# A change to a kernel

A Trainium2 kernel in raw Bass. Each change is traced through the code before it is run; then its result is given, and at the end why.

## The inputs

From the reference program:

~~~python
kernel_name = 'mk_perceiver_d1_seqx_r8_b7f3fa'
~~~

The reference program's inputs, by name, type and shape:

~~~text
x: float32 [16, 64, 128]
ctx_1024: float32 [16, 1601, 128]
L0_xattn_Wq: float32 [128, 128]
L0_xattn_bq: float32 [128]
L0_xattn_Wk: float32 [128, 128]
L0_xattn_bk: float32 [128]
L0_xattn_Wv: float32 [128, 128]
L0_xattn_bv: float32 [128]
L0_xattn_Wo: float32 [128, 128]
L0_xattn_bo: float32 [128]
L0_attn_ln1_w: float32 [128]
L0_attn_ln1_b: float32 [128]
L0_attn_ln2_w: float32 [128]
L0_attn_ln2_b: float32 [128]
L0_attn_in_proj_w: float32 [644, 128]
L0_attn_conv_w: float32 [384, 4]
L0_attn_conv_b: float32 [384]
L0_attn_dt_bias: float32 [4]
L0_attn_A_log: float32 [4]
L0_attn_D_param: float32 [4]
L0_attn_norm_w: float32 [256]
L0_attn_out_proj_w: float32 [128, 256]
L0_attn_fc_w: float32 [512, 128]
L0_attn_fc_b: float32 [512]
L0_attn_proj_w: float32 [128, 512]
L0_attn_proj_b: float32 [128]
L0_ffn_centroid: float32 [8, 128]
L0_ffn_Wg: float32 [8, 128, 342]
L0_ffn_bg: float32 [8, 342]
L0_ffn_W1: float32 [8, 128, 342]
L0_ffn_b1: float32 [8, 342]
L0_ffn_W2: float32 [8, 342, 128]
L0_ffn_b2: float32 [8, 128]
~~~

## The kernel

This version passes the check below. Parts that the changes do not touch are left out, as marked.

~~~python
from contextlib import ExitStack
import concourse.bass as bass
from concourse import mybir
ALU = mybir.AluOpType
ACT = mybir.ActivationFunctionType
AX = mybir.AxisListType
F32 = mybir.dt.float32
BF16 = mybir.dt.bfloat16
P = 128
B, LQ, LK = 16, 64, 1601
H, HD = 16, 8
T = B * LQ
NT = T // P
EPS = 1e-5
G = 4
GH = H // G
PAIR = 2 * HD
TERM = 3 * PAIR
HALVES = (0, 64)
NK = (LK + P - 1) // P
CH = 401
LKP = NK * P
LKS = 1632
VW, VH = GH * HD + 2, GH - 1
# ... lines 25 to 31 stand in the diff
K2_UNITS = (7, 10)
V_BK, V_BQ, V_LN1W, V_LN1B, V_LN2W, V_LN2B = 0, 1, 5, 6, 7, 8
V_CW, V_CB, V_D, V_NW, V_FCB = 9, 21, 24, 26, 28
V_BQL = 32
NV = 36
R_BV, R_BO, R_PB, R_ALOG, R_DTB = 0, 128, 256, 384, 388
NR = 392
MH = 4
E, NH, HT = 8, 3, 114
# ... lines 41 to 55 left out
def tail_at(i, k):
    at = NK * (i - B + 2) + k - TAIL
    found = [("w", p, 0) for p in range(3) if at == 5 * p + 5]
    found += [("s", p, 0) for p in range(3) if at == 5 * p]
    return found + [("o", p, 0) for p in range(3) if at == 5 * p + 4]
TOKENS = (0, P, 512, T)
# ... lines 62 to 88 left out
EMPTIED = {what: emptied(what) for what in ring_order()}
HOLDERS = ring_order()
def attention(nc, A, keep):
    with ExitStack() as ctx:
        def sb(name, shape, dt=F32):
            return ctx.enter_context(nc.sbuf_tensor(name, shape, dt))
# ... lines 95 to 173 left out
        s_laid = sem("s_laid")
# ... lines 175 to 181 left out
        def is_empty(e, what):
            act_did, count = EMPTIED[what]
            e.wait_ge(s_by_act if act_did else s_by_dve, count)
# ... lines 185 to 195 left out
        def _(sp):
# ... lines 197 to 201 left out
            def load_later():
# ... lines 203 to 205 left out
                sp.dma_start(keep.rows[:], A["rows"].to_broadcast([P, NR])).then_inc(s_later, 16)
# ... lines 207 to 212 left out
            def load(i, b):
# ... lines 214 to 217 left out
                for r in range(4):
                    at_step(i, C_STEP + r)
                    rows = slice(32 * r, 32 * r + 32)
                    sp.dma_start(ctx_in[rows, b % 2, :], A["ctx"][rows, b, :]).then_inc(s_ctx[b % 2], 16)
            def stack(i, b):
# ... lines 223 to 229 left out
                for t in range(2):
                    if t:
                        at_step(i, H_STEP)
                    for half in HALVES:
                        at = half + PAIR * t
                        sp.dma_start(k_stack[at:at + PAIR, n, :, :], k_hi[half:half + 64, :]).then_inc(done, 16)
# ... lines 236 to 240 left out
                for half in HALVES:
                    at = half + PAIR * 2
                    sp.dma_start(k_stack[at:at + PAIR, n, :, :], k_lo[half:half + 64, :]).then_inc(done, 16)
# ... lines 244 to 257 left out
            for i in range(-2, B):
# ... lines 259 to 266 left out
                if i == B - 4:
                    load_experts(0)
                    load_experts(1)
                    sp.dma_start(sel_in, A["sel"].rearrange("k h c -> k (h c)")).then_inc(s_selin, 16)
# ... lines 271 to 277 left out
        def _(pool):
# ... lines 279 to 281 left out
            pool.tensor_tensor(wkv_hi[:], wkv[:], one[:].unsqueeze(2).to_broadcast([P, 2, P]),
                               ALU.mult).then_inc(s_wsplit, 1)
            pool.wait_ge(s_wsplit, 1)
            pool.tensor_tensor(wkv_lo[:], wkv[:], wkv_hi[:], ALU.subtract).then_inc(s_wsplit, 1)
            def split(b):
# ... lines 287 to 290 left out
                pool.tensor_tensor(ctx_hi[:, n, 0:LK], ctx_in[:, n, :], one[:].to_broadcast([P, LK]),
                                   ALU.mult).then_inc(s_splithi, 1)
# ... lines 293 to 295 left out
            def split_keys(b):
                is_empty(pool, ("k", b, 1))
                pool.wait_ge(*stacks_of(b - 1))
                pool.tensor_tensor(k_hi[:, 0:LK], k_full[:, 0:LK], one[:].to_broadcast([P, LK]),
                                   ALU.mult).then_inc(s_khi, 1)
                pool.wait_ge(s_khi, b)
                pool.tensor_tensor(k_lo[:, 0:LK], k_full[:, 0:LK], k_hi[:, 0:LK], ALU.subtract).then_inc(s_klo, 1)
            def lay_queries(b):
# ... lines 304 to 307 left out
                for r in range(2):
                    pool.tensor_scalar(q_cur[:, b % NQ, :, r, :], q_terms[:, :, LQ * b:LQ * b + LQ],
                                       keep.marks[:, r:r + 1], None, ALU.mult).then_inc(s_qcur, 1)
# ... lines 311 to 325 left out
            def split_experts(m):
                pool.wait_ge(s_stage[m % 2], 16 * (m // 2 + 1))
                got = ctx_in[:, m % 2, 0:4 * NH * HT]
                hi = keep.w_hi[:, 2 * m:2 * m + 2].rearrange("p e g c -> p (e g c)")
                lo = keep.w_lo[:, 2 * m:2 * m + 2].rearrange("p e g c -> p (e g c)")
                pool.tensor_tensor(hi, got, one[:].to_broadcast([P, 4 * NH * HT]), ALU.mult).then_inc(s_expert, 1)
                pool.wait_ge(s_expert, 2 * m + 1)
                pool.tensor_tensor(lo, got, hi, ALU.subtract).then_inc(s_expert, 1)
            split_experts(0)
            split_experts(1)
            pool.wait_ge(s_later, 7 * 16)
# ... lines 337 to 343 stand in the diff
            pool.wait_ge(s_selin, 16)
            pool.tensor_copy(keep.sel[:].rearrange("k h c -> k (h c)"), sel_in).then_inc(s_laid, 1)
            pool.tensor_copy(keep.ident_bf[:], keep.ident[:]).then_inc(s_laid, 1)
            split_experts(2)
            split_experts(3)
        @block.tensor
        def _(pe):
            def product3(out, lhs_hi, lhs_lo, rhs_hi, rhs_lo):
# ... lines 352 to 354 left out
            def turn_x(part):
                w, first = half_free(pe, ("x", part, 0)), TOKENS[part]
                for t in range(first // P, TOKENS[part + 1] // P):
                    pe.wait_ge(s_xn, t + 1)
                    last = pe.transpose(wide[:, w, t * P - first:t * P - first + P], xn[:, t, :], keep.ident[:])
                last.then_inc(s_wide, 1)
            def queries(part, pair):
                w, toks = half_free(pe, ("q", part, pair)), slice(TOKENS[part], TOKENS[part + 1])
                is_empty(pe, ("x", part, 0))
                for j in range(2 if part else G):
                    at = 512 * j if part else P * j
                    last = pe.matmul(wide[:, w, at:at + toks.stop - toks.start], wq[:, 2 * pair + j, :],
                                     xnT[:, toks], start=True, stop=True)
                last.then_inc(s_wide, 1)
            def keys(b, half):
# ... lines 370 to 374 left out
                for c in range(2):
                    at = CH * (2 * half + c)
                    last = product3(wide[:, w, 512 * c:512 * c + CH], wkv_hi[:, 0, :], wkv_lo[:, 0, :],
                                    ctx_hi[:, n, at:at + CH], ctx_lo[:, n, at:at + CH])
                last.then_inc(s_wide, 1)
            def vals(b, half):
                n, w = b % 2, half_free(pe, ("v", b, half))
                for k in range(7 * half, 7 + 6 * half):
                    at = P * (k - 7 * half)
                    ks = slice(k * P, k * P + P)
                    last = product3(wide[:, w, at:at + P], ctx_hi[:, n, ks], ctx_lo[:, n, ks],
                                    wkv_hi[:, 1, :], wkv_lo[:, 1, :])
                last.then_inc(s_wide, 1)
            def maxima(b, u):
# ... lines 389 to 393 left out
                at = min(CH * part, LK - CH)
# ... lines 395 to 403 left out
            def turn_sums(p):
                w = half_free(pe, ("s", p, 0))
                pe.wait_ge(s_sums, 4 * p + 4)
                for t in range(2):
                    for j in range(GH):
                        at = P * (GH * t + j)
# ... lines 410 to 509 left out
        def _(act):
# ... lines 511 to 513 left out
            for half, there in enumerate((s_head, s_ctx[0])):
                ks = slice(2 * CH * half, min(2 * CH * half + 2 * CH, LK))
                act.wait_ge(there, 16)
                nc.scalar.copy(ctx_hi[:, 0, ks], ctx_in[:, 0, ks]).then_inc(s_first, 1)
            def first_keys(half):
                w = filled(act, ("k", 0, half))
                nc.scalar.activation(k_hi[:, 2 * CH * half:2 * CH * half + 2 * CH].rearrange("p (c k) -> p c k", c=2),
                                     wide[:, w, :].rearrange("p (c k) -> p c k", c=2)[:, :, 0:CH], ACT.Identity,
                                     bias=keep.vecs[:, V_BK:V_BK + 1]).then_inc(s_khi0, 1)
            def normalise(t):
                nc.scalar.activation(xn[:, t, :], keep.x[:, t, :], ACT.Identity, bias=shift_x[:, t:t + 1],
                                     scale=rstd[:, t:t + 1]).then_inc(s_xn, 1)
            def turned(part):
                w, toks = filled(act, ("x", part, 0)), slice(TOKENS[part], TOKENS[part + 1])
                nc.scalar.copy(xnT[:, toks], wide[:, w, 0:toks.stop - toks.start]).then_inc(s_by_act, 1)
            def query_high(part, pair):
# ... lines 530 to 533 left out
                for j in range(2 if part else G):
                    g, at = 2 * pair + j, 512 * j if part else P * j
                    last = nc.scalar.activation(q_high[:, n % 2, at:at + m], wide[:, w, at:at + m], ACT.Identity,
                                                bias=keep.vecs[:, V_BQL + g:V_BQL + g + 1],
                                                scale=keep.marks[:, M_LOW:M_LOW + 1])
# ... lines 539 to 543 left out
            nc.scalar.activation(rstd[:], rstd[:], ACT.Sqrt).then_inc(s_sqrt, 1)
# ... lines 545 to 556 left out
            def keys_out(b, half):
# ... lines 558 to 561 left out
                nc.scalar.activation(k_full[:, 2 * CH * half:2 * CH * half + 2 * CH].rearrange(
                    "p (c k) -> p c k", c=2), src, ACT.Identity,
                    bias=keep.vecs[:, V_BK:V_BK + 1]).then_inc(s_by_act, 1)
# ... lines 565 to 571 left out
            def sums_out(b):
                act.wait_ge(s_pv, NK * (b + 1))
                nc.scalar.copy(keep.sums[:, :, b * LQ:b * LQ + LQ],
                               sums[:, 0:GH * LQ].rearrange("p (j q) -> p j q", j=GH)).then_inc(s_sums, 1)
# ... lines 576 to 586 left out
            for i in range(B):
                for k in range(NK):
                    m, step = keys_of(k), NK * i + k
                    for p in range(2):
# ... lines 591 to 593 left out
                        nc.scalar.activation(
                            probs[0:m, step % NPROB, :].rearrange("r (g p c) -> r p g c", g=G, p=2)[:, p],
                            score[0:m, (2 * step + p) % NSCORE, :].rearrange("r (g c) -> r g c", g=G), ACT.Exp,
                            scale=HD ** -0.5).then_inc(s_exp, 1)
# ... lines 598 to 603 left out
        def _(dve):
            dve.memset(values[:].rearrange("p n k (g c) -> p (n k g) c", c=VW)[:, :, 0:VW:VW - 1],
                       1.0).then_inc(s_init, 1)
            for buf in (ctx_hi, ctx_lo):
                dve.memset(buf[:, :, LK:LKP], 0.0).then_inc(s_init, 1)
            for buf in (k_hi, k_lo):
                dve.memset(buf[:, LK:LKS], 0.0).then_inc(s_init, 1)
# ... lines 611 to 624 left out
            dve.tensor_scalar(rstd[:], mean_var[:, :, 1], EPS, None, ALU.add).then_inc(s_stat, 1)
# ... lines 626 to 628 left out
            dve.scalar_tensor_tensor(out=shift_x[:], in0=mean_var[:, :, 0], scalar=-1.0, in1=rstd[:],
                                     op0=ALU.mult, op1=ALU.mult).then_inc(s_norm, 1)
            dve.wait_ge(s_const, 16 * 5)
            dve.wait_ge(s_init, 6)
            for half in range(2):
# ... lines 634 to 636 left out
                dve.scalar_tensor_tensor(
# ... lines 638 to 640 left out
                    op0=ALU.add, op1=ALU.subtract).then_inc(s_klo0, 1)
                dve.wait_ge(s_klo0, half + 1)
                dve.sem_inc(s_by_dve, 1)
            for n, (_, part, pair) in enumerate(Q_ORDER):
                w, toks = filled(dve, ("q", part, pair)), slice(TOKENS[part], TOKENS[part + 1])
                dve.wait_ge(s_qhigh, n + 1)
                for j in range(2 if part else G):
                    g, at, m = 2 * pair + j, 512 * j if part else P * j, toks.stop - toks.start
# ... lines 649 to 673 left out
            def shifts(b):
# ... lines 675 to 679 left out
                dve.scalar_tensor_tensor(out=shift[:, :], in0=shift_hi[:, :],
                                         scalar=keep.marks[0:16, M_SIGN:M_SIGN + 1], in1=wide[0:16, w, 0:P],
                                         op0=ALU.mult, op1=ALU.add).then_inc(s_shift, 1)
# ... lines 683 to 685 left out
            def count(ins):
                small[0] += 1
                ins.then_inc(s_small, 1)
            def settle():
                dve.wait_ge(s_small, small[0])
            def divide(p):
# ... lines 692 to 702 left out
                for j in range(GH):
                    at = 1 + HD * j - 2 * (j // VH)
# ... lines 705 to 708 left out
                dve.tensor_tensor(o_tok[:, both, :], o_tok[:, both, :],
                                  keep.rows[:, R_BV:R_BV + P].unsqueeze(1).to_broadcast([P, 2, P]),
                                  ALU.add).then_inc(s_otok, 1)
# ... lines 712 to 770 left out
def mamba_mlp(nc, A, keep):
    with ExitStack() as ctx:
        def sb(name, shape, dt=F32):
            return ctx.enter_context(nc.sbuf_tensor(name, shape, dt))
# ... lines 775 to 778 left out
        rows, vecs, ident = keep.rows, keep.vecs, keep.ident
# ... lines 780 to 789 left out
        xbc = sb("xbc", [P, 4, T])
        zg = sb("zg", [P, 2, T])
        dt_x = sb("dt_x", [P, NT, MH])
        dt_a = sb("dt_a", [P, NT, MH])
        dt_e = sb("dt_e", [P, NT, MH])
        dt_u = sb("dt_u", [P, NT, MH])
        dt_l = sb("dt_l", [P, NT, MH])
        dt_m = sb("dt_m", [P, NT, MH])
        dt = sb("dt", [P, NT, MH])
        decay = sb("decay", [P, NT, MH])
        a_exp = sb("a_exp", [P, MH])
        sel, ident_bf, delta, wout_n = keep.sel, keep.ident_bf, keep.delta, keep.wout
# ... lines 802 to 810 stand in the diff
        ones = sb("ones", [P, 1])
        dtx = keep.sums[:, 0:2, :].rearrange("p c (t k) -> p (c t) k", k=2 * P)
        y_sq = keep.sums[:, 2:4, :]
        hid = conv
# ... lines 815 to 821 stand in the diff
        def tok(t):
            return slice(t * P, t * P + P)
        def half(h):
            return slice(512 * h, 512 * h + 512)
        def bank(n):
            return ps[:, n // 2, half(n % 2)] if n < 6 else pt[:, n - 6, :]
        MM_BANK = ((2, 3, 4), (5, 0, 1))
        Z_BANK = ((4, 7), (6, 5))
# ... lines 830 to 835 stand in the diff
            sp.dma_start(keep.bgu[:], A["bgu"]).then_inc(s["w"], 16)
            sp.dma_start(keep.b2[:], A["b2"]).then_inc(s["w"], 16)
            sp.dma_start(keep.cent[:], A["cent"]).then_inc(s["w"], 16)
            sp.wait_ge(s["w"], 64)
        @block.gpsimd
        def _(pool):
            for t in range(NT):
# ... lines 843 to 859 stand in the diff
                for k in range(2):
                    for j in range(GH):
                        last = pe.transpose(bank(2 + k)[:, tok(j)], keep.sums[:, j, tok(6 + k)], ident[:])
                last.then_inc(s["turn"], 1)
            def turn_tokens():
                pe.wait_ge(s["o"], 1)
                for k in range(2):
                    last = pe.transpose(bank(6)[:, tok(k)], o_tok[:, k, :], ident[:])
                last.then_inc(s["ot"], 1)
            def project_tokens():
                pe.wait_ge(s["otc"], 1)
                for k in range(2):
                    last = pe.matmul(bank(7)[:, tok(k)], oT[:, k, :], keep.wo[:], start=True, stop=True)
                last.then_inc(s["att"], 1)
            def turn_v(n, h, b):
                for t in range(4 * h, 4 * h + 4):
                    pe.wait_ge(s["ln"], n * NT + t + 1)
                    last = pe.transpose(bank(b)[:, tok(t % 4)], v[:, t, :], ident[:])
                last.then_inc(s["vt"], 1)
            def project_x(h, c):
                pe.matmul(bank(MM_BANK[h][c]), keep.win[:, 256 + P * c:256 + P * c + P], vT[:, half(h)],
# ... lines 881 to 891 left out
            for t in range(NT):
                last = pe.matmul(bank(6)[:, MH * t:MH * t + MH], vT[:, tok(t)], keep.win[:, 640:644],
# ... lines 894 to 897 left out
            for h in range(2):
                for c in range(2):
                    if c == 0:
                        pe.wait_ge(*((s["conv"], 3), (s["dts"], 2))[h])
                    elif h:
                        pe.wait_ge(s["conv"], 4)
                    pe.matmul(bank(Z_BANK[h][c]), keep.win[:, P * c:P * c + P], vT[:, half(h)],
                              start=True, stop=True).then_inc(s["zin"], 1)
            def spread(c):
                if c == 1:
                    pe.wait_ge(s["conv"], 6)
                if c >= 2:
# ... lines 910 to 917 stand in the diff
                    pe.wait_ge(s["dtx"], t - 1)
                for c in range(2):
                    last = pe.transpose(pt[:, t % 2, P * c:P * c + P], xbc[:, c, tok(t)], ident[:])
                last.then_inc(s["xt"], 1)
            pe.wait_ge(s["dp"], 3)
            for t in range(NT):
                last = pe.matmul(ps[0:3 * MH, 1, tok(t)], decay_parts[:, t, :], ident_bf[:], start=True, stop=True)
            last.then_inc(s["dpt"], 1)
            pe.wait_ge(s["dpc"], 1)
            spread(0)
# ... lines 928 to 935 stand in the diff
            spread(1)
            pe.wait_ge(s["zsil"], 4)
            turn_x(0)
            turn_x(1)
            spread(2)
            overlap(1)
# ... lines 942 to 958 stand in the diff
                pe.wait_ge(s["yc"], 2 * h + 2)
                for t in range(4 * h, 4 * h + 4):
# ... lines 961 to 969 stand in the diff
                pe.wait_ge(s["vtc"], 3 + h)
                for c in range(4):
                    if h == 0 and c == 3:
                        turn_v(1, 1, 1)
                    pe.matmul(bank(FC_BANK[h][c]), keep.wfc[:, P * c:P * c + P], vT[:, half(h)],
                              start=True, stop=True).then_inc(s["fc"], 1)
            for h in range(2):
                pe.wait_ge(s["gelu"], 4 * h + 4)
                for t in range(4):
                    for c in range(4):
                        last = pe.matmul(bank(FC_BANK[h][t])[:, 0:P], hid[:, c, tok(4 * h + t)], keep.wproj[:, c, :],
# ... lines 981 to 983 left out
            pe.wait_ge(s["cen"], 2)
            pe.wait_ge(s["vtc"], 5)
            pe.matmul(bank(2)[:, 0:E], keep.ones[:], keep.cent_sq[:], start=True, stop=True)
            for t in range(4):
                last = pe.matmul(bank(2)[:, E * t + E:E * t + 2 * E], keep.tT[:, tok(t)], keep.cent[:],
                                 start=True, stop=True)
            last.then_inc(s["dots"], 1)
            turn_v(2, 1, TURN_BANK[1])
        @block.scalar
        def _(act):
            def root(n, buf):
                if n > 1:
                    act.wait_ge(s["var"], n - 1)
                nc.scalar.activation(buf, buf, ACT.Sqrt).then_inc(s["sq"], 1)
            def turned(n, h, w, b):
                act.wait_ge(s["vt"], 2 * n + h + 1)
                nc.scalar.activation(vT[:, half(h)], bank(h), ACT.Identity, bias=vecs[:, b:b + 1],
                                     scale=vecs[:, w:w + 1]).then_inc(s["vtc"], 1)
            def last_tap(h, c):
                act.wait_ge(s["mm"], 3 * h + c + 1)
                nc.scalar.activation(conv[:, c, half(h)], bank(MM_BANK[h][c]), ACT.Identity,
                                     bias=vecs[:, V_CB + c:V_CB + c + 1],
                                     scale=vecs[:, V_CW + 4 * c + 3:V_CW + 4 * c + 4]).then_inc(s["tap"], 1)
            root(1, rstd12[:, :, 0:4])
            turned(0, 0, V_LN1W, V_LN1B)
            act.wait_ge(s["ot"], 1)
            nc.scalar.copy(oT[:].rearrange("p t c -> p (t c)"), bank(6)[:, 0:2 * P]).then_inc(s["otc"], 1)
# ... lines 1011 to 1013 left out
            turned(0, 1, V_LN1W, V_LN1B)
            def conv_silu(h):
                for c in range(4):
                    act.wait_ge(s["conv"], 3 * h + min(c, 2) + 1)
                    m, src = (P, conv[:, c, half(h)]) if c < 2 else (64, conv[64 * (c - 2):64 * (c - 1), 2, half(h)])
                    nc.scalar.activation(xbc[0:m, c, half(h)], src, ACT.Silu).then_inc(s["silu"], 1)
            def gate_silu(h):
                for c in range(2):
                    act.wait_ge(s["zin"], 2 * h + c + 1)
                    nc.scalar.activation(zg[:, c, half(h)], bank(Z_BANK[h][c]), ACT.Silu).then_inc(s["zsil"], 1)
            act.wait_ge(s["dts"], 4)
            nc.scalar.activation(dt_e[:], dt_a[:], ACT.Exp).then_inc(s["dte"], 1)
            nc.scalar.activation(a_exp[:], rows[:, R_ALOG:R_ALOG + MH], ACT.Exp).then_inc(s["dte"], 1)
            last_tap(0, 2)
            last_tap(1, 0)
            act.wait_ge(s["dts"], 5)
            nc.scalar.activation(dt_l[:], dt_u[:], ACT.Ln).then_inc(s["dte"], 1)
# ... lines 1031 to 1041 stand in the diff
                    conv_silu(1)
# ... lines 1043 to 1049 stand in the diff
                    nc.scalar.square(y_sq[:, c, half(h)], y[:, c, half(h)]).then_inc(s["ysq"], 1)
            for h in range(2):
                act.wait_ge(s["r"], 2 * h + 2)
                nc.scalar.activation(rms[:, 4 * h:4 * h + 4], rms[:, 4 * h:4 * h + 4], ACT.Sqrt).then_inc(s["rq"], 1)
# ... lines 1054 to 1062 stand in the diff
            for h in range(2):
                root(5 + h, rstd[:, 4 * h:4 * h + 4])
                if h == 0:
                    act.wait_ge(s["vt"], 5)
                    nc.scalar.copy(keep.tT[:, half(0)], bank(TURN_BANK[0])).then_inc(s["vtc"], 1)
            act.wait_ge(s["vt"], 6)
            nc.scalar.copy(keep.tT[:, half(1)], bank(TURN_BANK[1])).then_inc(s["vtc"], 1)
        @block.vector
        def _(dve):
            st = [0]
            def count(ins):
                st[0] += 1
                ins.then_inc(s["st"], 1)
            def settle():
                dve.wait_ge(s["st"], st[0])
            def one_by_one(*steps):
                for ins in steps:
                    count(ins())
                    settle()
            def moments(src, h, ahead=None):
                for t in range(4 * h, 4 * h + 4):
                    if ahead:
                        ahead(t)
                    count(dve.bn_stats(stats[:, t, :], src[:, t, :]))
                settle()
                for t in range(4 * h, 4 * h + 4):
                    count(dve.bn_aggr(mean_var[:, t, :], stats[:, t, :]))
                settle()
            def norm_request(src, h, ahead=None):
                moments(src, h, ahead)
                r = rstd[:, 4 * h:4 * h + 4]
                one_by_one(lambda: dve.tensor_scalar(r, mean_var[:, 4 * h:4 * h + 4, 1], EPS, None, ALU.add))
                dve.reciprocal(r, r).then_inc(s["var"], 1)
            def norm_apply(src, h, n, scales):
                dve.wait_ge(s["sq"], n)
                for t in range(4 * h, 4 * h + 4):
                    dve.tensor_scalar(v[:, t, :], src[:, t, :], mean_var[:, t, 0:1], scales[:, t:t + 1],
                                      ALU.subtract, ALU.mult).then_inc(s["ln"], 1)
            dve.memset(ones[:], 1.0).then_inc(s["ones"], 1)
            def divide_last():
# ... lines 1103 to 1105 left out
                raw = ps[:, 1, :].rearrange("p (t j g c) -> p t g j c", t=2, j=GH, g=G)
                count(dve.reciprocal(r[:, :, :, 0:VH], raw[:, :, :, 0:VH, 0]))
                count(dve.reciprocal(r[:, :, :, VH], raw[:, :, :, VH, 31]))
                settle()
                for j in range(GH):
                    at = 1 + HD * j - 2 * (j // VH)
                    count(dve.tensor_tensor(o[:, :, :, j, :], raw[:, :, :, j, at:at + HD],
                                            r[:, :, :, j].unsqueeze(3).to_broadcast([P, 2, G, HD]), ALU.mult))
                settle()
                dve.tensor_tensor(o_tok[:], o_tok[:],
                                  rows[:, R_BV:R_BV + P].unsqueeze(1).to_broadcast([P, 2, P]),
                                  ALU.add).then_inc(s["o"], 1)
            def residual_last():
                dve.wait_ge(s["att"], 1)
                dve.tensor_tensor(x1[:, 6:8, :], x1[:, 6:8, :],
                                  bank(7)[:, 0:2 * P].rearrange("p (t c) -> p t c", t=2), ALU.add).then_inc(s["x1"], 1)
            def second_moments():
# ... lines 1123 to 1135 left out
                dve.tensor_tensor(both, w, a, ALU.mult).then_inc(s["var"], 1)
# ... lines 1137 to 1141 left out
            def convolve(h, c):
                dve.wait_ge(s["tap"], 3 * h + c + 1)
# ... lines 1144 to 1146 left out
                for k in range(1, 4):
                    settle()
                    ins = dve.scalar_tensor_tensor(out=dst[:, :, k:], in0=src[:, :, 0:LQ - k],
                                                   scalar=cw[:, 3 - k:4 - k], in1=dst[:, :, k:],
                                                   op0=ALU.mult, op1=ALU.add)
                    if k < 3:
                        count(ins)
# ... lines 1154 to 1156 left out
            def step(ins):
                n[0] += 1
                ins.then_inc(s["dts"], 1)
                dve.wait_ge(s["dts"], n[0])
            def per_head(ap):
                return ap.unsqueeze(1).to_broadcast([P, NT, MH])
# ... lines 1163 to 1165 left out
            step(dve.tensor_tensor(dt_x[:], bank(6)[:, 0:MH * NT].rearrange("p (t h) -> p t h", h=MH),
                                   per_head(rows[:, R_DTB:R_DTB + MH]), ALU.add))
            step(dve.tensor_scalar(dt_a[:], dt_x[:], -1.0, None, ALU.mult))
# ... lines 1169 to 1172 left out
            step(dve.tensor_scalar(dt_u[:], dt_e[:], 1.0, None, ALU.add))
            step(dve.tensor_scalar(dt_a[:], dt_u[:], -1.0, None, ALU.add))
            step(dve.tensor_scalar(dt_m[:], dt_a[:], 0.0, None, ALU.is_equal))
            step(dve.tensor_tensor(dt_a[:], dt_a[:], dt_m[:], ALU.add))
            step(dve.reciprocal(dt_a[:], dt_a[:]))
            step(dve.tensor_tensor(dt_a[:], dt_a[:], dt_e[:], ALU.mult))
            convolve(1, 0)
            dve.wait_ge(s["dte"], 3)
            step(dve.tensor_tensor(dt_m[:], dt_m[:], dt_l[:], ALU.add))
            step(dve.tensor_tensor(dt_m[:], dt_m[:], dt_a[:], ALU.mult))
            step(dve.tensor_tensor(dt[:], dt[:], dt_m[:], ALU.add))
            step(dve.tensor_tensor(decay[:], dt[:], per_head(a_exp[:, 0:MH]), ALU.mult))
            assert n[0] == DT_LAST - 1
            convolve(1, 1)
            dve.wait_ge(s["dts"], DT_LAST)
            rest = decay
            for part in range(3):
                to = decay_parts[:, :, MH * part:MH * part + MH]
                if part < 2:
                    count(dve.tensor_copy(to, rest[:]))
                    settle()
                    dve.tensor_tensor(decay_rest[:], rest[:], to, ALU.subtract).then_inc(s["dp"], 1)
                    dve.wait_ge(s["dp"], part + 1)
                    rest = decay_rest
                else:
# ... lines 1198 to 1204 stand in the diff
                if c % 2 == 0:
                    dve.wait_ge(s["cb"], c // 2 + 1)
                if c == 0:
# ... lines 1208 to 1216 stand in the diff
                                      pt[:, t % 2, 0:2 * P].rearrange("p (h c) -> p h c", h=MH),
                                      dt[:, t, :].unsqueeze(2).to_broadcast([P, MH, 64]),
                                      ALU.mult).then_inc(s["dtx"], 1)
            dve.wait_ge(s["zsil"], 4)
# ... lines 1221 to 1232 stand in the diff
                dve.wait_ge(s["out"], h + 1)
                dve.tensor_scalar(rms[:, tiles], bank(6 + h)[:, tiles], 1.0 / 256, EPS,
                                  ALU.mult, ALU.add).then_inc(s["r"], 1)
                dve.wait_ge(s["r"], 2 * h + 1)
                dve.reciprocal(rms[:, tiles], rms[:, tiles]).then_inc(s["r"], 1)
                if h:
                    norm_apply(y1, 0, 3, rstd)
                dve.wait_ge(s["rq"], h + 1)
                for t in range(4 * h, 4 * h + 4):
                    dve.scalar_tensor_tensor(out=y1[:, t, :], in0=ps[:, CB_SLOT, tok(t)], scalar=rms[:, t:t + 1],
                                             in1=u[:, t, :], op0=ALU.mult, op1=ALU.add).then_inc(s["y1"], 1)
                dve.wait_ge(s["y1"], 4 * h + 4)
                norm_request(y1, h)
            norm_apply(y1, 1, 4, rstd)
            one_by_one(lambda: dve.tensor_tensor(keep.x[:], x1[:], y1[:], ALU.add),
                       lambda: dve.tensor_tensor(keep.x[:], keep.x[:], rows[:, R_PB:R_PB + P].unsqueeze(
                           1).to_broadcast([P, NT, P]), ALU.add))
            for h in range(2):
                def add(t):
                    dve.wait_ge(s["pr"], t + 1)
                    one_by_one(lambda: dve.tensor_tensor(keep.x[:, t, :], keep.x[:, t, :],
                                                         bank(FC_BANK[h][t % 4])[:, 0:P], ALU.add))
                norm_request(keep.x, h, add)
                norm_apply(keep.x, h, 5 + h, rstd)
            dve.wait_ge(s["dots"], 1)
            count(dve.tensor_copy(keep.dots[:], bank(2)[:, 0:5 * E]))
            one_by_one(lambda: dve.tensor_tensor(keep.norms[:], rstd[:], rstd[:], ALU.mult),
                       lambda: dve.scalar_tensor_tensor(out=keep.norms[:], in0=mean_var[:, :, 1], scalar=float(P),
                                                        in1=keep.norms[:], op0=ALU.mult, op1=ALU.mult))
            dve.wait_ge(s["vtc"], 5)
            dve.tensor_copy(keep.t_hi[:, half(0)], keep.tT[:, half(0)]).then_inc(s["tsp"], 1)
            dve.wait_ge(s["tsp"], 1)
            dve.tensor_tensor(keep.t_lo[:, half(0)], keep.tT[:, half(0)], keep.t_hi[:, half(0)],
                              ALU.subtract).then_inc(s["tsp"], 1)
def experts(nc, A, keep, out):
    with ExitStack() as ctx:
        def sb(name, shape, dt=F32):
            return ctx.enter_context(nc.sbuf_tensor(name, shape, dt))
# ... lines 1271 to 1274 left out
        tT, ident = keep.tT, keep.ident
# ... lines 1276 to 1298 left out
        def tok(t):
            return slice(t * P, t * P + P)
# ... lines 1301 to 1330 left out
        def _(pe):
            def route(step):
# ... lines 1333 to 1337 left out
                if step == 3:
                    pe.wait_ge(s["sel"], 1)
# ... lines 1340 to 1377 left out
        def _(act):
            def route(step):
                if step == 0:
                    act.wait_ge(s["top"], NT + 1)
                    nc.scalar.activation(far[:], far[:], ACT.Sqrt).then_inc(s["te"], 1)
                if step == 1:
                    act.wait_ge(s["rt"], 5)
                    nc.scalar.activation(gap[:], gap[:], ACT.Tanh, scale=0.5).then_inc(s["te"], 1)
# ... lines 1386 to 1390 left out
            def gates(e, h, par, between):
# ... lines 1392 to 1395 left out
                for n in range(NH):
# ... lines 1397 to 1399 left out
                    nc.scalar.activation(gate[:, w, :], gu[0:HT, w, 0, :], ACT.Silu,
                                         bias=gate_bias[:, par, n:n + 1]).then_inc(s["gate"], 1)
            per_expert(act, gates, lambda e, h, part: None, route)
        @block.vector
        def _(dve):
# ... lines 1405 to 1417 left out
            def route(part):
                if part == 0:
                    for h in range(2):
                        if h:
                            dve.wait_ge(s["nrm"], 1)
                        dots = small[:, 0, 0:4 * E] if h else keep.dots[:, E:5 * E]
# ... lines 1424 to 1438 left out
                if part == 4:
                    dve.wait_ge(s["b2"], 1)
                    dve.wait_ge(s["acc"], 2 * E)
                    dve.tensor_tensor(acc[:], acc[:], small[:].rearrange("p h (t c) -> p (h t) c", c=P),
                                      ALU.add).then_inc(s["sel"], 1)
                    dve.wait_ge(s["sel"], 2)
# ... lines 1445 to 1449 left out
                step(dve.tensor_scalar(wts[:, :, 0], gap[:], -0.5, 0.5, ALU.mult, ALU.add))
                step(dve.tensor_scalar(wts[:, :, 1], gap[:], 0.5, 0.5, ALU.mult, ALU.add))
                for k, to in ((0, pick), (1, we)):
                    step(dve.tensor_tensor(to[:], per_expert_of(keep.iota[:].unsqueeze(1)),
                                           per_expert_of(top_f[:, :, k:k + 1]), ALU.is_equal))
                    step(dve.tensor_tensor(to[:], to[:], per_expert_of(wts[:, :, k:k + 1]), ALU.mult))
                dve.tensor_tensor(we[:], we[:], pick[:], ALU.add).then_inc(s["sel"], 1)
                dve.wait_ge(s["sel"], 1)
            def weigh(e, h, part):
# ... lines 1459 to 1461 left out
                for t in range(4):
                    k = 4 * h + t
                    last = dve.scalar_tensor_tensor(
                        out=acc[:, k, :], in0=down[:, h, P * t:P * t + P],
                        scalar=we[:, k, bass.ds(e, 1)], in1=acc[:, k, :], op0=ALU.mult, op1=ALU.add)
                last.then_inc(s["acc"], 1)
            def hidden(e, h, par, between):
                for n in range(NH):
                    w = (3 * h + n) % 2
                    dve.wait_ge(s["gate"], e * 6 + (3 * h + n + 1))
                    dve.scalar_tensor_tensor(
                        out=hid[:, h, n, :], in0=gu[0:HT, w, 1, :],
                        scalar=bgu[:, bass.ds(e, 1), 1, n:n + 1].rearrange("p e c -> p (e c)"),
                        in1=gate[:, w, :], op0=ALU.add, op1=ALU.mult).then_inc(s["hid"], 1)
                if between:
                    between(1)
            per_expert(dve, hidden, weigh, route)
class Keep:
    pass
def program(nc, A, out):
    with ExitStack() as ctx:
        def sb(name, shape, dt=F32):
            return ctx.enter_context(nc.sbuf_tensor("keep_" + name, shape, dt))
# ... lines 1485 to 1491 stand in the diff
        keep.sums = sb("sums", [P, GH, T])
        keep.wo = sb("wo", [P, P])
        keep.win = sb("win", [P, 644])
        keep.wout = sb("wout", [P, 2, P])
        keep.wfc = sb("wfc", [P, 4 * P])
# ... lines 1497 to 1503 stand in the diff
        keep.mean_var = sb("mean_var", [P, NT, 2])
        keep.rstd12 = sb("rstd12", [P, 2, NT])
        keep.var12 = sb("var12", [P, NT])
        attention(nc, A, keep)
        keep.tT = sb("tT", [P, T])
        keep.bgu = sb("bgu", [HT, E, 2, NH])
        keep.b2 = sb("b2", [E, P])
        keep.cent = sb("cent", [P, E])
        keep.cent_sq = sb("cent_sq", [P, E])
        keep.ones = sb("ones", [P, P])
        keep.norms = sb("norms", [P, NT])
        keep.dots = sb("dots", [P, 5 * E])
        keep.t_hi = sb("t_hi", [P, T], BF16)
        keep.t_lo = sb("t_lo", [P, T], BF16)
        keep.w2 = sb("w2", [HT, E, NH, P])
        mamba_mlp(nc, A, keep)
        experts(nc, A, keep, out)
def lay_out(a):
    import numpy as np
    f = np.float32
    g = {k.replace("L0_", ""): np.asarray(v) for k, v in a.items()}
    wq = np.zeros((P, G, 2, 4, 2, HD), f)
# ... lines 1526 to 1536 stand in the diff
    def cols(v):
        return v.reshape(-1, P).T
    conv = g["attn_conv_w"].reshape(3, P, 4).transpose(1, 0, 2).reshape(P, 12)
    vecs = np.concatenate([
        cols(bk.reshape(-1)), bq.reshape(P, G), cols(g["attn_ln1_w"]), cols(g["attn_ln1_b"]),
        cols(g["attn_ln2_w"]), cols(g["attn_ln2_b"]), conv, cols(g["attn_conv_b"]),
        cols(np.repeat(g["attn_D_param"], 64)), cols(g["attn_norm_w"]), cols(g["attn_fc_b"]),
        np.where(marks[:, M_LOW:M_LOW + 1] > 0, bq.reshape(P, G), 0).astype(f)], 1)
    rows = np.concatenate([g["xattn_bv"], g["xattn_bo"], g["attn_proj_b"], g["attn_A_log"],
                           g["attn_dt_bias"]])[None]
    c = np.ascontiguousarray
    return {
        "x": c(g["x"].reshape(T, P)),
        "ctx": c(g["ctx_1024"].transpose(2, 0, 1)),
        "ident": np.eye(P, dtype=f),
        "nident": -np.eye(P, dtype=f),
        "marks": marks,
        "vecs": c(vecs),
        "iota": np.tile(np.arange(E, dtype=f), (P, 1)),
        "sel": c(np.broadcast_to(np.tile(np.eye(MH, dtype=f), (3, 1))[:, :, None], (3 * MH, MH, P))),
        "rows": c(rows),
        "wkv": c(np.stack([wk.reshape(P, P), g["xattn_Wv"].T], 1)),
        "wq": wq.reshape(P, G, P),
        "wo": c(g["xattn_Wo"].T),
        "win": c(g["attn_in_proj_w"].T),
        "wout": c(g["attn_out_proj_w"].T.reshape(2, P, P).transpose(1, 0, 2)),
        "wfc": c(g["attn_fc_w"].T),
        "wproj": c(g["attn_proj_w"].T.reshape(4, P, P).transpose(1, 0, 2)),
        "cent": c(g["ffn_centroid"].T),
        "wgu": c(np.stack([g["ffn_Wg"], g["ffn_W1"]], 0).transpose(2, 1, 0, 3)),
        "bgu": c(np.stack([g["ffn_bg"], g["ffn_b1"]], 0).reshape(2, E, NH, HT).transpose(3, 1, 0, 2)),
        "w2": c(g["ffn_W2"].reshape(E, NH, HT, P).transpose(2, 0, 1, 3)),
        "b2": c(g["ffn_b2"]),
    }
def kernel(**inputs):
    import numpy as np
# ... lines 1573 to 1581 left out
    return np.asarray(r.results[0]["out_0"]).reshape(B, LQ, P)
~~~

## The check

Each version is built for the chip and then run in the instruction-level simulator with its race detector on. The run must end, and the outputs must be finite and agree with the reference within bounds. A version can fail by a data race, a semaphore race, a deadlock, NaN or inf, wrong values, a read of memory that it has not written, or a refusal by the build. The simulator fills memory that was never written with NaN and refuses most reads of bytes that still belong to an earlier tile.

## Change 1, to the kernel above

~~~diff
--- before.py
+++ after.py
@@ -25,7 +25,7 @@
 NPROB, NSCORE, NSLOT, NQ = 4, 3, 3, 4
 PREFETCH = 3
 LEAD = 5
-M_LOW, M_SIGN = 2, 3
+M_LOW, M_SIGN, M_FIRST = 2, 3, 4
 V_STEPS, K_STEPS = (2, 5), (6, 8)
 H_STEP, L_STEP, C_STEP = 1, 3, 5
 TAIL = 10
@@ -337,7 +337,11 @@
             pool.wait_ge(s_xn, NT)
             pool.tensor_tensor(keep.x[:], keep.x[:], keep.rows[:, R_BO:R_BO + P].unsqueeze(1).to_broadcast(
                 [P, NT, P]), ALU.add).then_inc(s_xbias, 1)
-            pool.tensor_copy(keep.delta[:], keep.ident[:].unsqueeze(1).to_broadcast([P, 8, P])).then_inc(s_laid, 1)
+            pool.tensor_tensor(keep.delta[:], keep.ident[:, 0:LQ].unsqueeze(1).to_broadcast([P, 8, LQ]),
+                               keep.ident[:, LQ:P].unsqueeze(1).to_broadcast([P, 8, LQ]), ALU.add).then_inc(s_laid, 1)
+            for c in range(2):
+                pool.tensor_scalar(keep.skip[:, c, :], keep.ident[:], keep.vecs[:, V_D + c:V_D + c + 1], None,
+                                   ALU.mult).then_inc(s_laid, 1)
             for c in range(2):
                 pool.tensor_scalar(keep.wout[:, c, :], keep.wout[:, c, :], keep.vecs[:, V_NW + c:V_NW + c + 1], None,
                                    ALU.mult).then_inc(s_laid, 1)
@@ -802,9 +806,10 @@
         decay_parts = sb("decay_parts", [P, NT, 3 * MH], BF16)
         decay_rest = sb("decay_rest", [P, NT, MH])
         decayT = sb("decayT", [3 * MH, T], BF16)
-        decay_all = sb("decay_all", [P, 2, 8 * P])
-        gain = sb("gain", [P, 2, 8 * P])
-        mix = sb("mix", [P, NT, MH, P])
+        decay_all = sb("decay_all", [P, 2, 8 * LQ])
+        gain = sb("gain", [P, 2, 8 * LQ])
+        mix = sb("mix", [P, NT, MH, LQ])
+        root_of = sb("root_of", [P, 1])
         y = sb("y", [P, 2, T])
         rms = sb("rms", [P, NT])
         y1 = sb("y1", [P, NT, P])
@@ -815,7 +820,7 @@
         ps = pb("ps", [P, 3, 1024])
         pt = pb("pt", [P, 2, 512])
         names = ("w turn o ot otc att x1 st var sq u ln vt vtc dtp dts dte mm conv silu zin zsil "
-                 "ones dp dpt dpc tsp cen dots tap bc bcc bc0 scan cb mix xt dtx ya yc ysq yss out r rq y1 "
+                 "ones dp dpt dpc tsp cen dots tap bc bcc scan cb mix xt dtx ya yc ysq out r rq y1 "
                  "fc gelu pr")
         s = {n: sem("t_" + n) for n in names.split()}
         block = ctx.enter_context(nc.Block())
@@ -830,6 +835,8 @@
         FC_BANK = ((2, 3, 4, 6), (7, 0, 1, 5))
         TURN_BANK = (4, 6)
         BC_SLOT, CB_SLOT, YA_SLOT = (1, 0, 1, 0), 2, (0, 1)
+        def y_out(h, b, c):
+            return ps[:, YA_SLOT[h], 512 * b + 256 * c:512 * b + 256 * c + 256].rearrange("p (t q) -> p t q", q=LQ)
         @block.sync
         def _(sp):
             sp.dma_start(keep.w2[:], A["w2"]).then_inc(s["w"], 16)
@@ -843,17 +850,9 @@
                 pool.wait_ge(s["sq"], t // 4 + 1)
                 pool.tensor_scalar(u[:, t, :], x1[:, t, :], mean_var[:, t, 0:1], rstd12[:, 0, t:t + 1],
                                    ALU.subtract, ALU.mult).then_inc(s["u"], 1)
-            for c in range(4):
-                pool.wait_ge(s["bcc"], c + 1)
-                pool.memset(decay_all[:, c % 2, :].rearrange("p (c q) -> p c q", q=LQ)[:, :, 0:1],
-                            0.0).then_inc(s["bc0"], 1)
             pool.memset(keep.ones[:], 1.0).then_inc(s["cen"], 1)
             pool.wait_ge(s["w"], 64)
             pool.tensor_tensor(keep.cent_sq[:], keep.cent[:], keep.cent[:], ALU.mult).then_inc(s["cen"], 1)
-            for h in range(2):
-                pool.wait_ge(s["ysq"], 2 * h + 2)
-                pool.tensor_tensor(y_sq[:, 0, half(h)], y_sq[:, 0, half(h)], y_sq[:, 1, half(h)],
-                                   ALU.add).then_inc(s["yss"], 1)
         @block.tensor
         def _(pe):
             def turn_last():
@@ -910,8 +909,11 @@
                     pe.wait_ge(s["bcc"], c - 1)
                 for t in range(2):
                     for h in range(MH):
-                        last = pe.matmul(ps[:, BC_SLOT[c], P * (MH * t + h):P * (MH * t + h) + P],
-                                         sel[:, h, :], decayT[:, tok(2 * c + t)], start=True, stop=True)
+                        at = LQ * (MH * t + h)
+                        for b in range(2):
+                            first = P * (2 * c + t) + LQ * b
+                            last = pe.matmul(ps[LQ * b:LQ * b + LQ, BC_SLOT[c], at:at + LQ],
+                                             sel[:, h, 0:LQ], decayT[:, first:first + LQ], start=True, stop=True)
                 last.then_inc(s["bc"], 1)
             def turn_x(t):
                 if t >= 2:
@@ -928,8 +930,11 @@
             def overlap(h):
                 pe.wait_ge(s["silu"], 4 * h + 4)
                 for t in range(4 * h, 4 * h + 4):
-                    last = pe.matmul(ps[:, CB_SLOT, tok(t)], xbc[0:64, 2, tok(t)], xbc[0:64, 3, tok(t)],
-                                     start=True, stop=True)
+                    for b in range(2):
+                        first = P * t + LQ * b
+                        last = pe.matmul(ps[LQ * b:LQ * b + LQ, CB_SLOT, LQ * t:LQ * t + LQ],
+                                         xbc[0:64, 2, first:first + LQ], xbc[0:64, 3, first:first + LQ],
+                                         start=True, stop=True)
                 last.then_inc(s["cb"], 1)
             pe.wait_ge(s["zsil"], 1)
             overlap(0)
@@ -942,17 +947,29 @@
             spread(3)
             for t in range(2, NT):
                 turn_x(t)
+            def skipped(h2):
+                pe.wait_ge(s["bcc"], 4)
+                pe.wait_ge(s["silu"], 4 * h2 + 2)
+                for b in range(2):
+                    for c in range(2):
+                        pe.matmul(y_out(h2, b, c), keep.skip[:, c, :],
+                                  xbc[:, c, half(h2)].rearrange("p (t b q) -> p t b q", b=2, q=LQ)[:, :, b, :],
+                                  start=True, stop=False, skip_group_check=True)
+            skipped(0)
             for h2 in range(2):
-                pe.wait_ge(s["bcc"], 4)
-                pe.wait_ge(s["dtx"], 4 * h2 + 4)
                 for t in range(4):
                     pe.wait_ge(s["mix"], 4 * h2 + t + 1)
+                    pe.wait_ge(s["dtx"], 4 * h2 + t + 1)
                     for h in range(MH):
                         r = 64 * (h % 2)
-                        last = pe.matmul(ps[r:r + 64, YA_SLOT[h2], 512 * (h // 2) + P * t:512 * (h // 2) + P * t + P],
-                                         dtx[:, 4 * h2 + t, 64 * h:64 * h + 64], mix[:, 4 * h2 + t, h, :],
-                                         start=True, stop=True)
+                        for b in range(2):
+                            rows = slice(LQ * b, LQ * b + LQ)
+                            last = pe.matmul(y_out(h2, b, h // 2)[r:r + 64, t, :],
+                                             dtx[rows, 4 * h2 + t, 64 * h:64 * h + 64], mix[rows, 4 * h2 + t, h, :],
+                                             start=False, stop=True, skip_group_check=True)
                 last.then_inc(s["ya"], 1)
+                if h2 == 0:
+                    skipped(1)
             pe.wait_ge(s["mix"], NT)
             pe.wait_ge(s["ones"], 1)
             for h in range(2):
@@ -961,9 +978,11 @@
                     for c in range(2):
                         last = pe.matmul(ps[:, CB_SLOT, tok(t)], y[:, c, tok(t)], wout_n[:, c, :],
                                          start=(c == 0), stop=(c == 1))
-                pe.wait_ge(s["yss"], h + 1)
+                pe.wait_ge(s["ysq"], 2 * h + 2)
                 for t in range(4 * h, 4 * h + 4):
-                    last = pe.matmul(bank(6 + h)[:, t:t + 1], y_sq[:, 0, tok(t)], ones[:], start=True, stop=True)
+                    for c in range(2):
+                        last = pe.matmul(bank(6 + h)[:, t:t + 1], y_sq[:, c, tok(t)], ones[:],
+                                         start=(c == 0), stop=(c == 1))
                 last.then_inc(s["out"], 1)
             turn_v(1, 0, 0)
             for h in range(2):
@@ -1031,11 +1050,13 @@
             last_tap(1, 1)
             last_tap(1, 2)
             act.wait_ge(s["dts"], DT_LAST - 1)
-            nc.scalar.activation(decay[:], decay[:], ACT.Exp, scale=-1.0).then_inc(s["dts"], 1)
+            nc.scalar.activation(decay[:], decay[:], ACT.Exp, bias=keep.marks[:, M_FIRST:M_FIRST + 1],
+                                 scale=-1.0).then_inc(s["dts"], 1)
             conv_silu(0)
             act.wait_ge(s["dpt"], 1)
             nc.scalar.copy(decayT[:], ps[0:3 * MH, 1, :]).then_inc(s["dpc"], 1)
             gate_silu(0)
+            act.wait_ge(s["ones"], 1)
             for c in range(4):
                 if c == 1:
                     gate_silu(1)
@@ -1043,7 +1064,9 @@
                 act.wait_ge(s["bc"], c + 1)
                 if c >= 2:
                     act.wait_ge(s["scan"], c - 1)
-                nc.scalar.copy(decay_all[:, c % 2, :], ps[:, BC_SLOT[c], :]).then_inc(s["bcc"], 1)
+                nc.scalar.copy(decay_all[:, c % 2, :], ps[:, BC_SLOT[c], 0:8 * LQ]).then_inc(s["bcc"], 1)
+                if c == 1:
+                    nc.scalar.activation(root_of[:], ones[:], ACT.Sqrt)
             for h in range(2):
                 for c in range(2):
                     act.wait_ge(s["yc"], 2 * h + c + 1)
@@ -1054,9 +1077,10 @@
                 if h:
                     turned(1, 0, V_LN2W, V_LN2B)
                 root(3 + h, rstd[:, 4 * h:4 * h + 4])
-            turned(1, 1, V_LN2W, V_LN2B)
             for h in range(2):
                 for c in range(4):
+                    if h == 0 and c == 3:
+                        turned(1, 1, V_LN2W, V_LN2B)
                     act.wait_ge(s["fc"], 4 * h + c + 1)
                     nc.scalar.activation(hid[:, c, half(h)], bank(FC_BANK[h][c]), ACT.Gelu,
                                          bias=vecs[:, V_FCB + c:V_FCB + c + 1]).then_inc(s["gelu"], 1)
@@ -1198,7 +1222,7 @@
                     dve.tensor_copy(to, rest[:]).then_inc(s["dp"], 1)
             convolve(1, 2)
             for c in range(4):
-                dve.wait_ge(s["bc0"], c + 1)
+                dve.wait_ge(s["bcc"], c + 1)
                 dve.tensor_tensor_scan(gain[:, c % 2, :], decay_all[:, c % 2, :],
                                        delta[:].rearrange("p c q -> p (c q)"), 0.0,
                                        ALU.mult, ALU.add).then_inc(s["scan"], 1)
@@ -1208,9 +1232,9 @@
                     dve.wait_ge(s["dts"], DT_LAST)
                 dve.wait_ge(s["scan"], c + 1)
                 for t in (2 * c, 2 * c + 1):
-                    dve.tensor_tensor(mix[:, t, :, :], gain[:, c % 2, half(t % 2)].rearrange(
-                        "p (h q) -> p h q", h=MH), ps[:, CB_SLOT, tok(t)].unsqueeze(1).to_broadcast([P, MH, P]),
-                        ALU.mult).then_inc(s["mix"], 1)
+                    dve.tensor_tensor(mix[:, t, :, :], gain[:, c % 2, 256 * (t % 2):256 * (t % 2) + 256].rearrange(
+                        "p (h q) -> p h q", h=MH), ps[:, CB_SLOT, LQ * t:LQ * t + LQ].unsqueeze(1).to_broadcast(
+                        [P, MH, LQ]), ALU.mult).then_inc(s["mix"], 1)
                 for t in (2 * c, 2 * c + 1):
                     dve.wait_ge(s["xt"], t + 1)
                     dve.tensor_tensor(dtx[:, t, :].rearrange("p (h c) -> p h c", h=MH),
@@ -1221,12 +1245,10 @@
             for h in range(2):
                 dve.wait_ge(s["ya"], h + 1)
                 for c in range(2):
-                    count(dve.scalar_tensor_tensor(out=y[:, c, half(h)], in0=xbc[:, c, half(h)],
-                                                   scalar=vecs[:, V_D + c:V_D + c + 1],
-                                                   in1=ps[:, YA_SLOT[h], half(c)], op0=ALU.mult, op1=ALU.add))
-                    settle()
-                    dve.tensor_tensor(y[:, c, half(h)], y[:, c, half(h)], zg[:, c, half(h)],
-                                      ALU.mult).then_inc(s["yc"], 1)
+                    def by_batch(buf):
+                        return buf[:, c, half(h)].rearrange("p (t b q) -> p b t q", b=2, q=LQ)
+                    got = ps[:, YA_SLOT[h], :].rearrange("p (b c t q) -> p c b t q", b=2, c=2, q=LQ)[:, c]
+                    dve.tensor_tensor(by_batch(y), got, by_batch(zg), ALU.mult).then_inc(s["yc"], 1)
             dve.wait_ge(s["u"], NT)
             for h in range(2):
                 tiles = slice(4 * h, 4 * h + 4)
@@ -1485,7 +1507,7 @@
         keep = Keep()
         keep.x = sb("x", [P, NT, P])
         keep.ident = sb("ident", [P, P])
-        keep.marks = sb("marks", [P, 4])
+        keep.marks = sb("marks", [P, 5])
         keep.vecs = sb("vecs", [P, NV])
         keep.rows = sb("rows", [P, NR])
         keep.iota = sb("iota", [P, E])
@@ -1497,7 +1519,8 @@
         keep.wproj = sb("wproj", [P, 4, P])
         keep.w_hi = sb("w_hi", [P, E, 2, NH * HT], BF16)
         keep.w_lo = sb("w_lo", [P, E, 2, NH * HT], BF16)
-        keep.delta = sb("delta", [P, 8, P])
+        keep.delta = sb("delta", [P, 8, LQ])
+        keep.skip = sb("skip", [P, 2, P])
         keep.sel = sb("sel", [3 * MH, MH, P], BF16)
         keep.ident_bf = sb("ident_bf", [P, P], BF16)
         keep.stats = sb("stats", [P, NT, 6])
@@ -1526,11 +1549,12 @@
     bq = np.zeros((2, 4, 2, HD, G), f)
     wq[:, :, :, :3] = g["xattn_Wq"].T.reshape(P, G, 2, 1, 2, HD)
     bq[:, :3] = g["xattn_bq"].reshape(G, 2, 1, 2, HD).transpose(1, 2, 3, 4, 0)
-    marks = np.zeros((2, 4, 2, HD, 4), f)
+    marks = np.zeros((2, 4, 2, HD, 5), f)
     for h in range(2):
         marks[:, :3, h, :, h] = 1
     marks[:, 1, :, :, M_LOW] = 1
-    marks = marks.reshape(P, 4)
+    marks = marks.reshape(P, 5)
+    marks[0, M_FIRST] = marks[LQ, M_FIRST] = -1e4
     marks[4:8, M_SIGN] = marks[12:16, M_SIGN] = -1
     wk = g["xattn_Wk"].T.reshape(P, G, 2, 2, HD).transpose(0, 2, 3, 4, 1)
     bk = g["xattn_bk"].reshape(G, 2, 2, HD).transpose(1, 2, 3, 0)
~~~

### Trace

1. Diff, in order.
- Constants: `M_FIRST = 4`, a fifth column of `marks`.
- Attention, pool: `keep.delta` becomes [P, 8, 64], the sum of both halves of `ident`; new `keep.skip` [P, 2, P]; `s_laid` gets two more increments.
- mamba SBUF: `decay_all`, `gain`, `mix` halved; new `root_of`.
- Semaphores `bc0` and `yss` go. New view `y_out` into `ps`.
- Pool: the memset of `decay_all` and the add of `y_sq` go.
- PE: `spread` and `overlap` work per 64-token batch; `skipped` is new; the y products use `start=False`; the sums of `y_sq` accumulate over c.
- ACT: Exp gets a bias, the copy is of 512 columns, an extra Sqrt is added, and `turned(1, 1)` moves.
- DVE: the scan waits on `bcc`; the mix shapes and the `y` formula change.
- Host: `marks` has five columns.

2. Space. Per partition, `decay_all` and `gain` each lose 4096 bytes, `mix` loses 8192 and `delta` 2048. `skip` adds 1024, and `marks` and `root_of` a few bytes. The total shrinks.

3. Does the decay still reset at each batch? The memset is gone. Exp now computes `-decay + bias` with -1e4 on partitions 0 and 64, which are q = 0 of both batches of each tile. The result is 0, and its three bf16 parts are 0. `marks` reshapes as 2*4*2*8 = 128 rows of 5. The reset is kept.

4. `delta[p, :, q]` is 1 where q = p mod 64, since each row of `ident` holds one 1. Both Pool inputs are in SBUF. `skip` reads `V_D + c`, columns 24 and 25, from the same `vecs` that the `V_NW` product reads after the `s_later` wait. Both are written in attention under `keep`, before mamba. Any wait on `s_laid` in left-out lines is not visible.

5. `spread`: for t=0, h=0, b=0 the output is partitions 0-63, columns 0-63. For t=1, h=3, b=1 it is partitions 64-127, columns 448-511. Each slot uses one bank: bank 2 for c=0 and 2, bank 0 for c=1 and 3. Every matmul is complete in itself, so cleared bits harm nothing. Reuse is held by `pe.wait_ge(s["bcc"], c - 1)`, and the first use of bank 2 by `dpc`. The copy takes exactly 8*64 = 512 columns.

6. Scan: `bc0` c+1 used to imply `bcc` c+1, and now `dve.wait_ge(s["bcc"], c + 1)` is direct. ACT overwrites `decay_all` for c=2 after `scan` 1. The mix for t=1 reads `gain` 256-511, the columns of t=1. Values agree with the 64-wide blocks.

7. `overlap`: tile t goes to columns 64t. Tiles 0-3 used to be in bank 4 and tiles 4-7 in bank 5; now all eight are in bank 4. Can `overlap(1)` write bank 4 while DVE reads tiles 0-3 there? PE waits before it for `zsil` 4, `bcc` 1 and `silu` 8. None of these follows a `mix` increment. DVE may then be in the mix of t=0 to 3, reading columns 0-255, while PE writes 256-511. The bytes are disjoint, so no value is lost by addressing, but the Trainium skill's PSUM page says that two engines in one bank and quadrant collide even at disjoint columns. This stays an unordered bank sharing. Whether they meet depends on time: `silu` 8 comes after six ACT Silus following `bcc` 1, by which point the mixes of t=0 and 1 are likely done, while those of t=2 and 3 still need the c=1 copy and a scan. A collision is possible, not certain.

8. `skipped(0)`: waits are `bcc` 4 and `silu` 2, which cover `xbc` c=0 and 1 of half 0. `skipped(1)` waits for `silu` 6. Banks 0 and 1 are free: bank 0 by `bcc` 4, bank 1 by `conv` 6 in `spread(1)`. Banks 2 and 3 are free by `bcc` 4 and `dpc`. Operands are SBUF fp32 [P, 4, 64], output 256 columns, legal.

9. Written-bits of `skipped(0)`. `y_out(0, b, c)` starts at 512*b + 256*c in slot 0, so b picks the bank and c picks half of that bank. All four matmuls have `start=True` and cover 128 partitions.
- b=0, c=0: bank 0 bits cleared, then set on columns 0-255; data D*x for channels 0-127.
- b=0, c=1: `start=True` again in bank 0. The skill's PSUM page gives the zero region as the whole 2 KiB bank on the quadrants written. The bits of columns 0-255 are cleared, their data kept; columns 256-511 are set.
- b=1 does the same in bank 1.

10. The y products that follow have `start=False`. For t=0, h=0, b=0: rows 0-63, columns 0-63 of bank 0, bit clear. The matmul overwrites instead of adding, so D*x is lost. For h=1, rows 64-127 have the same columns on other quadrants, also clear: lost. For h=2 and 3, columns 256-319 have the bit set, and the sum is right. At t=3, h=0 uses columns 192-255, still clear. Each element gets just one such product, so nothing restores the skip term. `skipped(1)` repeats this in banks 2 and 3.

11. Is there something that closes this? No VectorE or ScalarE write could set bits, and there is no matmul between. `skip_group_check=True` silences the group check and does not change the flags. DVE then computes `got * by_batch(zg)` with no D term of its own, as the old `scalar_tensor_tensor` with `V_D` is gone. Thus `y` for channels 0-127 lacks D*x in every token, finite but wrong.

12. Row tiles: b=0 contracts rows 0-63 into one bank and b=1 rows 64-127 into the other, so no two row tiles of the y products share a bank. `dtx` is waited per t at 4*h2+t+1. The DVE read has three free dims (b, t, q), of the same rank as those of `divide_last`.

13. `y_sq`: PE waits for `ysq` 2h+2 and sums c=0 then c=1 in a group that closes before the next t starts. This accumulation is sound.

14. `turned(1, 1)` at c=3: PE issues `turn_v(1, 1, 1)` before the FC matmul of c=3, and ACT needs only `fc` 1-3 before it. No cycle. The extra Sqrt reads `ones` after `ones` 1, and nobody reads `root_of`.

15. Forecast. The lost skip term is certain on every schedule under the bank-wide clearing rule; the sharing of bank 4 between `overlap(1)` and the mixes is only a possible conflict. Wrong values are expected first, with a bank conflict as the runner-up. A `D_param` near zero would hide the fault, but the values are not shown.

Verdict before the run: it gives wrong values (chance of passing: 14 in 100).

### Result

The version failed with a data race.

~~~text
PsumBankConflict: PSUM bank conflict (core 0): PE WRITE(ps) and the earlier DVE READ(ps) both use PSUM bank 4, partitions 0-31, and nothing orders them: the earlier instruction is DVE instruction #501 and engine PE is only synchronized with DVE instructions through #498.
Prior Instruction I-9101 : DVE TensorTensor out=[dt.float32@mix_set+256:[[2048, 128], [1, 256]]] in=[dt.float32@gain_set+256:[[1024, 128], [1, 256]], dt.float32@ps_set+2112:[[3072, 128], [0, 4], [1, 64]]] op=AluOpType.mult  update:S[t_mix]++1
Current Instruction I-8599 :  PE Matmult wait:S[t_silu]>=8 out=[dt.float32@ps_set+2304:[[3072, 64], [1, 64]]] in=[dt.float32@xbc_set+3584:[[4096, 64], [1, 64]], dt.float32@xbc_set+2560:[[4096, 64], [1, 64]]] start_tensor_calc=True stop_tensor_calc=True tile_size=(64, 64) tile_position=(0, 0) 
~~~

## Trying a fix

Step 7 found this fault: the read at `ps_set+2112` is the mix of t=1, the write at `ps_set+2304` is `overlap(1)` at t=4, both in bank 4, with DVE known only through #498 of #501. Steps 9 and 10 found the lost skip term, also mended.

~~~diff
--- before.py
+++ after.py
@@ -933,5 +933,5 @@
                     for b in range(2):
                         first = P * t + LQ * b
-                        last = pe.matmul(ps[LQ * b:LQ * b + LQ, CB_SLOT, LQ * t:LQ * t + LQ],
+                        last = pe.matmul(ps[LQ * b:LQ * b + LQ, CB_SLOT, P * t:P * t + LQ],
                                          xbc[0:64, 2, first:first + LQ], xbc[0:64, 3, first:first + LQ],
                                          start=True, stop=True)
@@ -955,5 +955,5 @@
                         pe.matmul(y_out(h2, b, c), keep.skip[:, c, :],
                                   xbc[:, c, half(h2)].rearrange("p (t b q) -> p t b q", b=2, q=LQ)[:, :, b, :],
-                                  start=True, stop=False, skip_group_check=True)
+                                  start=(c == 0), stop=False, skip_group_check=True)
             skipped(0)
             for h2 in range(2):
@@ -1234,5 +1234,5 @@
                 for t in (2 * c, 2 * c + 1):
                     dve.tensor_tensor(mix[:, t, :, :], gain[:, c % 2, 256 * (t % 2):256 * (t % 2) + 256].rearrange(
-                        "p (h q) -> p h q", h=MH), ps[:, CB_SLOT, LQ * t:LQ * t + LQ].unsqueeze(1).to_broadcast(
+                        "p (h q) -> p h q", h=MH), ps[:, CB_SLOT, P * t:P * t + LQ].unsqueeze(1).to_broadcast(
                         [P, MH, LQ]), ALU.mult).then_inc(s["mix"], 1)
                 for t in (2 * c, 2 * c + 1):
~~~

A pitch of P puts tiles 4 to 7 back in bank 5, free after `zsil` 4 and read only after `cb` 2. With `start=(c == 0)` each bank is cleared once, so c=1 overwrites clear bits and leaves those of c=0 set; the products then add to both. No count or space changes. The remaining risk is a hidden fault in left-out waits, or the check of full-row and half-row matmuls sharing a bank. Chance of passing: 84 in 100.

The patched version passed the check.

The run confirms that the three edits together pass; it tested none alone, and the patched version was not run on a chip. The patch cures both faults. Tiles 4 to 7 return to bank 5 and the narrow 64-column products stay, so what it gives up is only the dense packing of tiles in bank 4. By the printed waits, `pe.wait_ge(s["mix"], 4)` before `overlap(1)` would also order the two accesses and keep the packing, since the mixes of t=0 to 3 do not need `cb` 2; that version was not run.

## Why change 1 failed

The Trainium skill's PSUM page decides it: two engines may not be in one bank and quadrant at once, even at disjoint columns. Before the change tiles 4-7 lay at `tok(t)`, in a bank of their own, and that split alone kept `overlap(1)` off the bank that `mix` read. For the skip term the rule is the zero region: one `start=True` clears the bits of the whole bank on the quadrants written.

The trace in hindsight. Step 7 found the sharing and that no wait follows `mix`, but step 15 ranked it as "only a possible conflict". That weighed whether the accesses meet in time. The check's race detector asks for an ordering; with none in the waits before `overlap(1)`, the report was due, and it comes while the kernel runs, before outputs are compared. Step 7's "the mixes of t=0 and 1 are likely done" was a timing guess; t=1 is the tile named.

Steps 9-11 named a second fault, the lost D*x for channels 0-127. By the PSUM page's zero region this holds, but the first run stopped on the race and the patched version mends both at once, so its effect was not run. With `start=(c == 0)` the c=1 matmul finds clear bits, overwrites its own columns, and leaves those of c=0 set.

To carry over. When a change packs PSUM results more tightly, recompute which bank each tile falls in, and require a wait chain between the accesses, reads and writes alike, of two different engines to one bank and quadrant. Under a race detector, rank a missing chain as a failure without estimating timing.
